# A change to a kernel

A Trainium2 kernel in raw Bass. Each change is traced through the code before it is run; then its result is given, and at the end why.

## The inputs

From the reference program:

~~~python
kernel_name = 'mk_gps_d1_gnn_r8_e02db2'
~~~

The reference program's inputs, by name, type and shape:

~~~text
x: float32 [6250, 256]
src: int32 [200000]
dst: int32 [200000]
edge_weight1: float32 [200000, 1]
L0_gnn_W_bases: float32 [256, 128]
L0_gnn_W_comb: float32 [256, 96]
L0_gnn_b_comb: float32 [96]
L0_gnn_conv_bias: float32 [256]
L0_gnn_gn_weight: float32 [256]
L0_gnn_gn_bias: float32 [256]
L0_gnn_gn_mean_scale: float32 [256]
L0_mix_t: float32 [4]
L0_mix_w_qkv: float32 [256, 384]
L0_mix_mem_kv: float32 [2, 4, 32, 4]
L0_mix_w_out: float32 [128, 256]
L0_mix_b_out: float32 [256]
L0_mix_g_out: float32 [256]
L0_mix_g_pre: float32 [256]
L0_ffn_Wr: float32 [256, 8]
L0_ffn_br: float32 [8]
L0_ffn_W1: float32 [8, 256, 256]
L0_ffn_b1: float32 [8, 256]
L0_ffn_g1: float32 [8, 256]
L0_ffn_be1: float32 [8, 256]
L0_ffn_m1: float32 [8, 256]
L0_ffn_v1: float32 [8, 256]
L0_ffn_W2: float32 [8, 256, 256]
L0_ffn_b2: float32 [8, 256]
L0_ffn_g2: float32 [8, 256]
L0_ffn_be2: float32 [8, 256]
L0_ffn_m2: float32 [8, 256]
L0_ffn_v2: float32 [8, 256]
L0_ffn_Wo: float32 [8, 256, 256]
L0_ffn_bo: float32 [8, 256]
~~~

## The kernel

This version passes the check below. Parts that the changes do not touch are left out, as marked.

~~~python
from contextlib import ExitStack
import concourse.bass as bass
from concourse import mybir
F32 = mybir.dt.float32
I32 = mybir.dt.int32
F32R = mybir.dt.float32r
ALU = mybir.AluOpType
ACT = mybir.ActivationFunctionType
AX = mybir.AxisListType
N = 6250
E = 200000
D = 256
P = 128
KD = D // P
NT = -(-N // P)
LAST = N - (NT - 1) * P
HEADS, BASES, AGGS = 8, 4, 3
F = D // HEADS
BF = BASES * F
KC = BASES * AGGS
CW = HEADS * KC
AH, AD, MEM = 4, 32, 4
HID = AH * AD
EX = 8
LN_EPS, GN_EPS, BN_EPS = 1e-5, 1e-5, 1e-3
BIG = 3.0e38
FAR = 1.0e9
U = 16
HW = U // 2
WIN = -(-E // (P * U))
T = WIN * U
RW = BF + 4
ST = AGGS * BF
FULL = E // T
REST = E - FULL * T
LB = 125
NB = E // LB
LP = 100
LC = NB // LP
PAIRS = NT // 2
PASS = PAIRS + 1
PLAIN = WIN - 3 * PASS
UNITS = 2 * PASS
SQ = 4
GT = 2
GN = GT * P
GROUPS = NT // GT
ROUNDS = EX + 1
L_START = 4
L3_START = 3 * GT
RING2 = 2
def done(n):
    return n + 1 + RING2
def free(n):
    return n + 1
class Chain:
    def __init__(self, eng, sem):
        self.eng, self.sem, self.base, self.n = eng, sem, 0, 0
    def __call__(self, ins):
        ins.then_inc(self.sem, 1)
        self.n += 1
        self.eng.wait_ge(self.sem, self.base + self.n)
    def mark(self, ins):
        ins.then_inc(self.sem, 1)
        self.n += 1
    def enter(self, i, per):
        self.start, self.per = self.base + self.n, per
        self.base, self.n = self.start + i * per, 0
    def leave(self, times):
        assert self.n == self.per, (self.n, self.per)
        self.base, self.n = self.start + times * self.per, 0
def as_f32(ap):
    return ap.bitcast(F32)
def bcast(ap, shape):
    return ap.broadcast_to(shape)
def program(nc, a, y, scratch):
    ctx = ExitStack()
    with ctx:
        def sb(name, shape, dt=F32):
            return ctx.enter_context(nc.sbuf_tensor(name, shape, dt))
        def sem(name):
            return ctx.enter_context(nc.semaphore(name))
        X = sb("X", [P, NT * D])
        X3 = X[:, :].rearrange("p (i d) -> p i d", d=D)
        sizes = {"R1": NT * D, "TB": NT * RW, "CB": NT * CW, "AUX": 3 * EX * KD * D}
        with ExitStack() as first_use:
            R1, TB, CB, AUX = [first_use.enter_context(nc.sbuf_tensor(n, [P, w], F32)) for n, w in sizes.items()]
        R1H, TBH, CBH, AUXH = [ctx.enter_context(nc.sbuf_tensor(n + "_rounded", [P, w], F32R)) for n, w in sizes.items()]
        H3 = R1[:, :].rearrange("p (i d) -> p i d", d=D)
        blk = R1[:, 0:NT * LB].bitcast(I32).rearrange("p (i j) -> p i j", j=LB)
        OH = -(-NT * LB // 64) * 64
        below = R1[:, OH:OH + NT * LB].rearrange("p (i j) -> p i j", j=LB)
# ... lines 93 to 98 left out
        GS = 2 * RW
# ... lines 100 to 106 left out
        dst_all = AUX[:, T + U:T + U + T + 2].bitcast(I32)
# ... lines 108 to 131 left out
        endsT = AUX[0:NT, o:o + P]
# ... lines 133 to 140 left out
        PRE = 2
        GR = 7
# ... lines 143 to 145 left out
        EWN = EX * KD * D
        EW = [AUX[:, n * EWN:(n + 1) * EWN] for n in range(3)]
        EWH, EWL = [[t[:, n * EWN:(n + 1) * EWN] for n in range(3)] for t in (R1H, AUXH)]
        EWP = [[t.rearrange("p (e k n) -> p e k n", e=EX, k=KD) for t in (EWH[n], EWL[n])] for n in range(3)]
        HB = 2 * 2 * KD * GN
# ... lines 151 to 153 left out
        acc = TB[:, o:o + 2 * GT * D].rearrange("p (b s n) -> p b s n", b=2, s=GT)
        assert o + 2 * GT * D <= NT * RW
        xg = CBH[:, 0:HB].rearrange("p (b q f) -> p b q f", b=2, q=2)
# ... lines 157 to 160 left out
        wT = CB[0:EX, o + 3 * D:o + 3 * D + GN]
# ... lines 162 to 165 left out
        node = sb("node", [P, NT], I32)
        lk = sb("lk", [LP, LC], I32)
        lo = sb("lo", [LP, LC], I32)
        hi = sb("hi", [LP, LC], I32)
        tabs = sb("tabs", [P, 24, NT])
        (hist, tot, incl, bf, cnt, ends, starts, edges, deg, dinv, has, nohas, mean, var, rstd,
         nmr, rn, opr, ta, tb_, tc, posf, one_nt, spare) = [tabs[:, n, :] for n in range(24)]
        bidx = sb("bidx", [P, NT], I32)
        pos = sb("pos", [P, NT], I32)
        bn6 = sb("bn6", [P, 2, 6])
        mv = sb("mv", [P, 2, 2])
        nrm = sb("nrm", [P, 8])
        esum = sb("esum", [P, 4 * AH])
        iw = sb("iw", [P, U], I32)
        wr = sb("wr", [P, KD, EX])
        bo = sb("bo", [EX, D])
        gpre = sb("gpre", [P, KD])
        rows = sb("rows", [P, 4, D])
        conv_b, gn_w, gn_b, gn_s = [rows[:, n, :] for n in range(4)]
        b_comb = sb("b_comb", [P, CW])
        b_r = sb("b_r", [P, EX])
        bnp = sb("bnp", [5 * EX * KD, 2, P])
# ... lines 188 to 196 left out
        nidx = sb("nidx", [P, 1], I32)
# ... lines 198 to 204 left out
        bank = [ctx.enter_context(nc.psum_tensor(f"bank{n}", [P, 512], F32)) for n in range(8)]
# ... lines 206 to 211 left out
        def row_of(v):
            return v.partition_broadcast(P)
        s_pad = sem("s_pad"); s_lk = sem("s_lk")
        XCH = 4
        s_x = [sem(f"s_x{n}") for n in range(XCH + 1)]
        s_runs = sem("s_runs"); s_w = sem("s_w"); s_wide = sem("s_wide")
        s_mask = sem("s_mask"); s_con = sem("s_con"); s_blk = sem("s_blk")
        s_oh = sem("s_oh"); s_hist = sem("s_hist"); s_hists = sem("s_hists"); s_pref = sem("s_pref"); s_bidx = sem("s_bidx")
        s_dve = sem("s_dve"); s_act = sem("s_act")
        s_step = sem("s_step"); s_q1 = sem("s_q1"); s_q2 = sem("s_q2")
        s_xs = sem("s_xs"); s_tr = sem("s_tr"); s_xt = sem("s_xt"); s_bs = sem("s_bs"); s_tb = sem("s_tb")
        s_xst = [sem("s_xst0"), sem("s_xst1")]
        s_e = sem("s_e"); s_eT = sem("s_eT"); s_eTs = sem("s_eTs"); s_ed = sem("s_ed"); s_sld = sem("s_sld")
# ... lines 225 to 236 left out
        s_nix = sem("s_nix"); s_en = sem("s_en"); s_dgw = sem("s_dgw"); s_Bw = sem("s_Bw")
# ... lines 238 to 246 left out
        CONST = 7
        block = ctx.enter_context(nc.Block())
        @block.sync
        def _(sp):
            with nc.allow_non_contiguous_dma(reason="one edge of each block"):
                sp.dma_start(lk[:, :], dst1.rearrange("(p c j) -> p c j", c=LC, j=LB)[:, :, LB - 1]).then_inc(s_lk, 16)
            tiles = (NT - 1) // XCH
            for n in range(XCH):
                sp.dma_start(X3[:, n * tiles:(n + 1) * tiles, :],
                             x_in[n * tiles * P:(n + 1) * tiles * P, :].rearrange("(i p) d -> p i d", p=P)).then_inc(s_x[n], 16)
            sp.wait_ge(s_pad, 5)
            sp.dma_start(X3[0:LAST, NT - 1, :], x_in[(NT - 1) * P:N, :]).then_inc(s_x[XCH], 16)
            even = FULL // 16 * 16
# ... lines 260 to 271 left out
            sp.dma_start(xtd[(NT - 1) * P:NT * P, :], xt[:, 0, :, :].rearrange("p k n -> p (k n)")).then_inc(s_xst[0], 16)
            sp.wait_ge(s_eTs, 1)
            sp.dma_start(e_d[1:NT * P + 1, :].rearrange("(i p) a -> i (p a)", p=P), endsT[:, :]).then_inc(s_ed, 16)
            sp.wait_ge(s_con, CONST)
            sp.dma_start(e_d[0:1, :], upto[1:2, 0:1]).then_inc(s_ed, 16)
            sp.wait_ge(s_ed, 32)
# ... lines 278 to 280 left out
            def window(w, loads=(None, None)):
                for h in range(2):
                    if loads[h]:
                        load_tile(*loads[h])
                    sp.wait_ge(s_max, w * U + (h + 1) * HW + U)
                    sp.wait_ge(s_sum, w * U + (h + 1) * HW + U)
                    for to, ring_, c in ((W_run[0], stm, BF), (W_run[1], sts, 2 * BF)):
                        sp.dma_start(to[:, bass.ds(w * (U * c) + h * HW * c, HW * c)],
                                     ring_[:, h * HW:(h + 1) * HW, :].rearrange("p a b -> p (a b)")).then_inc(s_out[h], 16)
            def load_tile(n, ti, h):
                sp.wait_ge(s_pu, free(n))
                sp.dma_start(xl[:, h, :, :].rearrange("p k n -> p (k n)"), xtd[bass.ds(ti * P, P), :]).then_inc(s_xl[h], 16)
# ... lines 293 to 306 left out
                window(w)
            sp.wait_ge(s_ph, done(NT - 1))
            for n, name in enumerate(("L0_ffn_W1", "L0_ffn_W2", "L0_ffn_Wo")):
                for k in range(KD):
                    sp.dma_start(EW[n].rearrange("p (e k n) -> p e k n", e=EX, k=KD)[:, :, k, :], a[name][:, k * P:(k + 1) * P, :].rearrange("e p n -> p e n")).then_inc(s_ew[n], 16)
            def store(g, b, n=GT):
                sp.wait_ge(s_acc, (g + 1) * (ROUNDS * GT) + GT)
                if n == GT:
                    sp.dma_start(y[bass.ds(g * GN, GN), :].rearrange("(s p) d -> p s d", p=P), acc[:, b, :, :]).then_inc(s_y[b], 16)
                else:
                    sp.dma_start(y[(NT - 1) * P:N, :], acc[0:LAST, b, 0, :]).then_inc(s_y[b], 16)
            store(0, 0)
            with sp.Fori(0, GROUPS // 2 - 1) as i:
# ... lines 320 to 326 left out
        def _(pool):
            pool.iota(iota[:, :], pattern=[[1, P]], base=0, channel_multiplier=0).then_inc(s_con, 1)
            pool.iota(node[:, :], pattern=[[P, NT]], base=0, channel_multiplier=1).then_inc(s_con, 1)
            pool.memset(ident[:, :], 0.0).then_inc(s_mask, 1)
            pool.memset(ones[:, :], 1.0).then_inc(s_con, 1)
            pool.wait_ge(s_con, 3)
            pool.wait_ge(s_mask, 1)
            pool.affine_select(out=upto[:, :], in_=ones[:, :], compare_op=ALU.is_ge, fill=0.0, base=0,
                               pattern=[[1, P]], channel_multiplier=-1).then_inc(s_con, 1)
            pool.affine_select(out=ident[:, :], in_=ident[:, :], compare_op=ALU.not_equal, fill=1.0, base=0,
                               pattern=[[-1, P]], channel_multiplier=1).then_inc(s_con, 1)
            pool.affine_select(out=ones_last[:, :], in_=ones[:, :], compare_op=ALU.is_ge, fill=0.0, base=LAST - 1,
                               pattern=[[0, P]], channel_multiplier=-1).then_inc(s_con, 1)
            pool.memset(TB3[:, :, BF + 1:RW], 0.0).then_inc(s_con, 1)
            for n, name in enumerate(("L0_gnn_conv_bias", "L0_gnn_gn_weight", "L0_gnn_gn_bias", "L0_gnn_gn_mean_scale")):
                pool.dma_start(rows[:, n, :], row_of(a[name])).then_inc(s_wide, 16)
            pool.dma_start(b_comb[:, :], row_of(a["L0_gnn_b_comb"])).then_inc(s_wide, 16)
            pool.dma_start(b_r[:, :], row_of(a["L0_ffn_br"])).then_inc(s_wide, 16)
            pool.wait_ge(s_bidx, 1)
            for i in range(NT):
                pool.indirect_dma_start(out=blk[:, i, :], out_offset=None, in_=dst_blocks,
                                        in_offset=bass.IndirectOffsetOnAxis(ap=bidx[:, i:i + 1], axis=0)).then_inc(s_blk, 16)
            pool.wait_ge(s_ed, 32)
            pool.wait_ge(s_nix, 1)
            pool.indirect_dma_start(out=col[:, 3:4], out_offset=None, in_=e_d[:, :],
                                    in_offset=bass.IndirectOffsetOnAxis(ap=nidx[:, 0:1], axis=0)).then_inc(s_en, 16)
            pool.wait_ge(s_tbl, 16)
            pool.dma_start(b_out, row_of(a["L0_mix_b_out"])).then_inc(s_wide, 16)
            pool.dma_start(g_out, row_of(a["L0_mix_g_out"])).then_inc(s_wide, 16)
            with pool.Fori(0, WIN) as w:
                for u in range(U):
# ... lines 358 to 363 left out
                    pool.indirect_dma_start(out=ring[:, u, 0:RW], out_offset=None, in_=tbl[:, :],
                                            in_offset=bass.IndirectOffsetOnAxis(ap=iw[:, u:u + 1], axis=0)).then_inc(s_g[u], 16)
            pool.wait_ge(s_iw, 2 * WIN + 2)
            pool.wait_ge(s_out[0], 32 * WIN + 32)
# ... lines 368 to 379 left out
            for i in range(NT):
                if i >= GR:
                    pool.wait_ge(s_pr, done(i - GR))
                for wd, c0, c1 in parts:
                    pool.indirect_dma_start(out=got[:, i % GR, c0:c1], out_offset=None, in_=wd[:, :],
                                            in_offset=bass.IndirectOffsetOnAxis(ap=pos[:, i:i + 1], axis=0)).then_inc(s_gf[i % GR], 16)
            for n in range(3):
                pool.wait_ge(s_wh, n + 1)
                pool.tensor_tensor(EWL[n], EW[n], as_f32(EWH[n]), ALU.subtract).then_inc(s_wl, 1)
        @block.scalar
        def _(act):
# ... lines 391 to 395 left out
            act.dma_start(wo[:, :], a["L0_mix_w_out"]).then_inc(s_w, 16)
            act.dma_start(wr[:, :, :], a["L0_ffn_Wr"].rearrange("(k p) n -> p k n", p=P)).then_inc(s_w, 16)
            act.dma_start(bo[:, :], a["L0_ffn_bo"]).then_inc(s_w, 16)
            for l in range(2):
                for n, name in enumerate(("b", "g", "be", "m", "v")):
# ... lines 401 to 407 left out
                act.sem_inc(s, RING2)
            act.sem_inc(s_h1, KD)
            act.sem_inc(s_h2, KD)
            act.wait_ge(s_q1, 1)
            act.activation(tb_, ta, ACT.Sqrt).then_inc(s_q2, 1)
            act.wait_ge(s_q1, 2)
            act.activation(tb_, ta, ACT.Sqrt).then_inc(s_q2, 1)
            def tile_a(n, i, h):
                act.wait_ge(s_tr, done(n))
                act.wait_ge(s_bs, free(n))
                act.wait_ge(s_xst[h], i * 16 + 16)
                act.activation(xt[:, h, :, :].rearrange("p k n -> p (k n)"), bank[5 * h][:, 0:D], ACT.Copy).then_inc(s_xt, 1)
            def tile_b(n, h):
                act.wait_ge(s_bs, done(n))
                act.activation(TB3[:, bass.ds(n, 1), 0:BF].rearrange("p a f -> p (a f)"), bank[1 + h][:, 0:BF], ACT.Copy).then_inc(s_tb, 1)
            with act.Fori(0, PAIRS) as i:
                for h in range(2):
                    tile_a(i * 2 + h, i, h)
                for h in range(2):
                    tile_b(i * 2 + h, h)
            tile_a(NT - 1, PAIRS, 0)
            tile_b(NT - 1, 0)
            act.wait_ge(s_q1, 3)
            act.activation(tb_, ta, ACT.Sqrt).then_inc(s_q2, 1)
            act.wait_ge(s_runs, 16 * 7)
            act.wait_ge(s_pad, 5)
            for h in range(2):
                act.copy(iw[:, h * HW:(h + 1) * HW], idx_all[:, h * HW:(h + 1) * HW]).then_inc(s_iw, 1)
            act.wait_ge(s_bnv, 1)
            act.activation(bnt[:, :, :].rearrange("p a b -> p (a b)"), bns[:, :, :].rearrange("p a b -> p (a b)"), ACT.Sqrt).then_inc(s_bnq, 1)
            def window(w, hook):
                for u in range(U):
                    act.wait_ge(s_g[u], w * 16 + 16)
                    act.activation(ring[:, u, RW:RW + BF], ring[:, u, 0:BF], ACT.Copy, scale=ring[:, u, BF:BF + 1]).then_inc(s_prod, 1)
                    if u % HW == HW - 1:
                        h = u // HW
                        act.copy(iw[:, h * HW:(h + 1) * HW], idx_all[:, bass.ds(w * U + U + h * HW, HW)]).then_inc(s_iw, 1)
                    if hook:
                        hook(u)
            def pass_c(n, h, s, last=False):
                R = LAST if last else P
                if s == 2:
                    act.wait_ge(s_pu, done(n + UNITS))
                    act.wait_ge(s_cx, free(n))
                    act.activation(vs[0:R, h, 0:HID], bank[5 + h][0:R, 0:HID], ACT.Copy, scale=rn[0:R, bass.ds(n, 1)])
                    act.wait_ge(s_kt, done(n))
                    act.activation(ek[0:R, h, :], kt[0:R, h, :], ACT.Exp).then_inc(s_ek, 2 if last else 1)
            def pass_d(i, u, m=2):
                if u == 4:
# ... lines 457 to 490 left out
            def h_out(n, b):
                act.wait_ge(s_ph, done(n))
                act.activation(H3[:, bass.ds(n, 1), :].rearrange("p a f -> p (a f)"), bank[1 + b][:, 0:D], ACT.Copy).then_inc(s_h, 1)
# ... lines 494 to 497 left out
            def square(n, b):
                act.wait_ge(s_hc, n + 1)
                act.wait_ge(s_vr, n + 1)
                act.activation(sq[:, b, :], H3[:, bass.ds(n, 1), :].rearrange("p a f -> p (a f)"), ACT.Square).then_inc(s_sq, 1)
# ... lines 502 to 507 left out
            def evac(l, g, e, w, m_bias):
                sL, sh = ((s_L1, s_h1), (s_L2, s_h2))[l]
                q = g * EX + e
                act.wait_ge(s_lo[l], q + 1)
                if l == 0:
                    act.wait_ge(s_L2, q * 2 + (L_START - 2))
                else:
                    act.wait_ge(s_L3, g * (ROUNDS * GT) + e * GT + (GT if e >= 2 else 0) + L3_START - 2 * GT)
                for m in range(KD):
                    act.wait_ge(sL, q * 2 + (m + 1 + L_START))
                    bias, scale = bnb[:, l, m_bias + m:m_bias + m + 1], bns[:, l, m_bias + m:m_bias + m + 1]
                    act.activation(hf[:, l, m * w:(m + 1) * w], bank[2 * l + m][:, 0:w], ACT.Relu, bias=bias, scale=scale).then_inc(sh, 1)
            def front_root(G, ng=GT):
                act.wait_ge(s_f1, G + 1)
                act.activation(ln[:, 1, 0:ng], ln[:, 0, 0:ng], ACT.Ln).then_inc(s_ln, 1)
                act.wait_ge(s_ln, G + 1)
                act.activation(ln[:, 2, 0:ng], ln[:, 1, 0:ng], ACT.Exp, scale=-0.5).then_inc(s_f2, 1)
            def front_out(G, gb, w=GN):
                act.wait_ge(s_f4, G + 1)
                act.activation(xg[:, gb, 0, 0:KD * w], bank[6][:, 0:KD * w], ACT.Copy).then_inc(s_f5, 1)
# ... lines 528 to 547 left out
            for n in range(3):
                act.wait_ge(s_ew[n], 16 * KD)
                act.wait_ge(s_bo, min(-(-(n + 1) * EWN // D), NT))
                act.activation(EWH[n], EW[n], ACT.Copy).then_inc(s_wh, 1)
            evac(0, 0, 0, GN, 0)
# ... lines 553 to 559 left out
        def _(pe):
# ... lines 561 to 566 left out
            pe.sem_inc(s_L3, L3_START)
            pe.wait_ge(s_con, CONST)
            pe.wait_ge(s_oh, 2)
            for c in range(LC):
                mm = pe.matmul(bank[3][:, 0:NT], oh_lo[:, c, :], oh_hi[:, c, :], start=(c == 0), stop=(c == LC - 1))
            mm.then_inc(s_hist, 1)
            pe.wait_ge(s_hists, 1)
            pe.matmul(bank[3][:, 64:64 + NT], upto[:, :], hist, start=True, stop=True)
            pe.matmul(bank[3][:, 128:128 + NT], ones[:, :], hist, start=True, stop=True).then_inc(s_pref, 1)
            pe.wait_ge(s_w, 16 * 20)
            def turn(n, h):
                pe.wait_ge(s_xs, done(n))
                pe.wait_ge(s_xt, free(n))
                for k in range(KD):
                    mm = pe.transpose(bank[5 * h][:, k * P:(k + 1) * P], xs[:, h, k * P:(k + 1) * P], ident[:, :])
                mm.then_inc(s_tr, 1)
            def base(n, h):
                pe.wait_ge(s_xt, done(n))
                pe.wait_ge(s_tb, free(n))
                for k in range(KD):
                    mm = pe.matmul(bank[1 + h][:, 0:BF], xt[:, h, k, :], wb[:, k, :], start=(k == 0), stop=(k == KD - 1))
                mm.then_inc(s_bs, 1)
            with pe.Fori(0, PAIRS) as i:
                for h in range(2):
                    turn(i * 2 + h, h)
                for h in range(2):
                    base(i * 2 + h, h)
            turn(NT - 1, 0)
            base(NT - 1, 0)
            pe.wait_ge(s_e, 1)
            pe.transpose(bank[3][0:NT, 0:P], ends, ident[:, :]).then_inc(s_eT, 1)
            pe.wait_ge(s_sld, 16)
            pe.transpose(bank[3][:, 128:128 + NT], startsT[:, :], ident[0:NT, 0:NT]).then_inc(s_sT, 1)
            for l in range(2):
                mm = pe.transpose(bank[4][:, l * P:l * P + 5 * EX * KD], bnp[:, l, :], ident[0:5 * EX * KD, 0:5 * EX * KD])
            mm.then_inc(s_bnT, 1)
            pe.wait_ge(s_dgw, 1)
            pe.matmul(bank[0][:, 0:P], ones[:, :], diag[:, :], start=True, stop=True).then_inc(s_Bw, 1)
            def unit(ps, i, h, parts, inc=1):
                pe.wait_ge(s_xl[h], i * 16 + 16 * (ps * (PAIRS if h else PASS) + 1))
                for to, c0, c1 in parts:
                    for k in range(KD):
                        mm = pe.matmul(bank[to + h][:, 0:c1 - c0], xl[:, h, k, :], wc[:, k, c0:c1], start=(k == 0), stop=(k == KD - 1))
                mm.then_inc(s_pu, inc)
            pe.wait_ge(s_tb, done(NT - 1))
            pe.wait_ge(s_mask, 3)
            with pe.Fori(0, PAIRS) as i:
                for h in range(2):
# ... lines 615 to 628 left out
            def ctx_mm(n, h, last=False):
                R = LAST if last else P
                pe.wait_ge(s_ek, done(n))
                pe.matmul(bank[3][:, 0:HID + 1], ek[0:R, h, :], vs[0:R, h, :], start=False, stop=last).then_inc(s_cx, 2 if last else 1)
            def kv(n, i, h, inc=1):
                pe.wait_ge(s_kt, free(n))
                pe.wait_ge(s_ek, free(n))
                unit(1, i, h, ((1, CW, CW + HID), (5, CW + HID, CW + 2 * HID)), inc)
# ... lines 637 to 652 left out
            def q_mm(i, m=2):
                for h in range(m):
                    unit(2, i, h, ((1, CW + 2 * HID, CW + 3 * HID),), 3 - m)
            def mix(i, m=2):
                pe.wait_ge(s_qn, i + 1)
                for h in range(m):
                    mm = pe.transpose(bank[4][:, h * P:(h + 1) * P], qn[:, h, :], ident[:, :])
                mm.then_inc(s_qT, 1)
                pe.wait_ge(s_qTc, i + 1)
                pe.wait_ge(s_mo, i + 1)
                for h in range(m):
                    mm = pe.matmul(bank[5 + h][:, 0:D], qT[:, h, :], m2[:, :], start=True, stop=True)
                mm.then_inc(s_mx, 1)
# ... lines 666 to 686 left out
            def add_up(n, b):
                pe.wait_ge(s_pr, done(n))
                pe.wait_ge(s_h, free(n))
                for k in (*range(2 * BASES), *range(2 * BASES + PRE, KC)):
                    mm = pe.matmul(bank[1 + b][:, 0:D], ident[:, :], prod[:, b, k, :], start=(k == 0), stop=(k == KC - 1))
                mm.then_inc(s_ph, 1)
            def sum_nodes(n, start=False, stop=False):
                pe.wait_ge(s_h, done(n))
                return pe.matmul(bank[3][:, 0:D], ones[:, :], H3[:, bass.ds(n, 1), :].rearrange("p a f -> p (a f)"), start=start, stop=stop)
# ... lines 696 to 706 left out
            def sum_squares(n, b, w, start=False, stop=False):
                pe.wait_ge(s_sq, done(n))
                pe.matmul(bank[4][:, 0:D], w, sq[:, b, :], start=start, stop=stop).then_inc(s_vr, 1)
# ... lines 710 to 717 left out
            PARTS = ((0, 0), (1, 0), (0, 1))
            def front_turn(G, w=GN):
                pe.wait_ge(s_f3, G + 1)
                for k in range(KD):
                    for s in range(w // P):
                        mm = pe.transpose(bank[6][:, k * w + s * P:k * w + (s + 1) * P], xf[:, s, k * P:(k + 1) * P], ident[:, :])
                mm.then_inc(s_f4, 1)
            def layer(l, g, e, gb, w):
                q = g * EX + e
# ... lines 727 to 732 left out
                for parts in (PARTS[:2], PARTS[2:]):
                    if l == 1 and parts == PARTS[2:]:
                        pe.wait_ge(s_lo[0], q + 2)
                    for m in range(KD):
# ... lines 737 to 742 left out
                        if parts == PARTS[2:]:
                            mm.then_inc(sL, 1)
            def layer3(g, e, w):
                q = g * EX + e
                if isinstance(g, int) and g == 0:
                    pe.wait_ge(s_wl, 3)
                pe.wait_ge(s_lo[1], q + 2)
                ng = w // P
                h2 = hid[1][:, e % 2, :, :]
                for s in range(ng):
                    pe.wait_ge(s_acc, g * (ROUNDS * GT) + (e * GT + s + 1))
                    for wp, xp in PARTS:
                        for k in range(KD):
                            mm = pe.matmul(bank[4 + s][:, 0:D], h2[:, xp, k * w + s * P:k * w + (s + 1) * P], EWP[2][wp][:, e, k, :],
                                           start=(wp == 0 and xp == 0 and k == 0), stop=(xp == 1 and k == KD - 1))
                    mm.then_inc(s_L3, 1 if ng == GT else GT)
            def router(g, gb, w):
                pe.wait_ge(s_wTc, g + 1)
                for s in range(w // P):
                    for part in range(2):
                        for k in range(KD):
                            mm = pe.matmul(bank[7][:, s * EX:(s + 1) * EX], as_f32(xg[:, gb, part, k * w + s * P:k * w + (s + 1) * P]), wr[:, k, :],
                                           start=(part == 0 and k == 0), stop=(part == 1 and k == KD - 1))
                mm.then_inc(s_lg, 1)
            def weights_out(g, gb, w):
                pe.wait_ge(s_ws, g + 1)
                for s in range(w // P):
                    mm = pe.transpose(bank[7][0:EX, s * P:(s + 1) * P], wsm[:, gb, s, :], ident[:, :])
                mm.then_inc(s_wT, 1)
            def bias_round(g, w):
                pe.wait_ge(s_wTc, g + 2)
                ng = w // P
                for s in range(ng):
                    pe.wait_ge(s_acc, g * (ROUNDS * GT) + (EX * GT + s + 1))
                    pe.matmul(bank[4 + s][:, 0:D], wT[:, s * P:(s + 1) * P], bo[:, :],
                              start=True, stop=True).then_inc(s_L3, 1 if ng == GT else GT)
            def first(g, gb, w):
                pe.wait_ge(s_f5, g + 1)
                pe.wait_ge(s_f6, g + 1)
                layer(0, g, 0, gb, w)
                router(g, gb, w)
# ... lines 784 to 809 left out
            bias_round(GROUPS, P)
        @block.vector
        def _(v):
            ch = Chain(v, s_dve)
            for s in (s_xs, s_kb, s_kt, s_pr):
                v.sem_inc(s, RING2)
            v.sem_inc(s_acc, GT)
            for h in range(2):
                v.sem_inc(s_lo[h], 1)
                v.sem_inc(s_out[h], 32)
                v.sem_inc(s_y[h], 16)
                v.sem_inc(s_xst[h], 16)
            v.memset(idx_all[96:P, REST:T + U], 0).then_inc(s_pad, 1)
            v.memset(idx_all[0:96, T:T + U], 0).then_inc(s_pad, 1)
            v.memset(dst_all[96:P, REST + 1:T + 1], -1).then_inc(s_pad, 1)
            v.memset(dst_all[0:1, 0:1], -1).then_inc(s_pad, 1)
            v.memset(X3[96:P, NT - 1, :], 0.0).then_inc(s_pad, 1)
            def inv_root(y, val, t):
                ch(v.tensor_tensor(t, y, y, ALU.mult))
                ch(v.tensor_tensor(t, t, val, ALU.mult))
                ch(v.tensor_scalar(t, t, -0.5, 1.5, ALU.mult, ALU.add))
                ch(v.tensor_tensor(y, y, t, ALU.mult))
            v.wait_ge(s_lk, 16)
            ch.mark(v.tensor_scalar(lo[:, :], lk[:, :], P - 1, None, ALU.bitwise_and))
            ch(v.tensor_scalar(hi[:, :], lk[:, :], 7, None, ALU.arith_shift_right))
            v.wait_ge(s_con, CONST)
            v.tensor_tensor(oh_lo, bcast(iota[0:LP, :].unsqueeze(1), [LP, LC, P]), bcast(lo[:, :].unsqueeze(2), [LP, LC, P]),
                            ALU.is_equal).then_inc(s_oh, 1)
# ... lines 838 to 847 left out
            ch(v.tensor_scalar(bf, bf, float(NB - 1), None, ALU.min))
            v.tensor_copy(bidx[:, :], bf).then_inc(s_bidx, 1)
            def stats(n):
                ch.mark(v.bn_stats(bn_x[:, bass.ds(n, 1), :].rearrange("p a f -> p (a f)"), X3[:, bass.ds(n, 1), :].rearrange("p a f -> p (a f)")))
# ... lines 852 to 866 left out
            ch(v.scalar_tensor_tensor(out=var, in0=tc, scalar=0.25, in1=var, op0=ALU.mult, op1=ALU.add))
            v.tensor_scalar(ta, var, LN_EPS, None, ALU.add).then_inc(s_q1, 1)
            v.wait_ge(s_q2, 1)
            ch(v.reciprocal(rstd, tb_))
            inv_root(rstd, ta, tc)
            ch(v.scalar_tensor_tensor(out=nmr, in0=mean, scalar=-1.0, in1=rstd, op0=ALU.mult, op1=ALU.mult))
            ch(v.tensor_tensor(tc, rstd, rstd, ALU.mult))
            ch(v.tensor_scalar(opr, rstd, 1.0, None, ALU.add))
            v.scalar_tensor_tensor(out=ta, in0=var, scalar=float(D), in1=tc, op0=ALU.mult, op1=ALU.mult).then_inc(s_q1, 1)
            def norm(n, h):
                v.wait_ge(s_tr, free(n))
                v.tensor_scalar(xs[:, h, :], X3[:, bass.ds(n, 1), :].rearrange("p a f -> p (a f)"), rstd[:, bass.ds(n, 1)], nmr[:, bass.ds(n, 1)],
                                ALU.mult, ALU.add).then_inc(s_xs, 1)
            with v.Fori(0, PAIRS) as i:
                for h in range(2):
                    norm(i * 2 + h, h)
            norm(NT - 1, 0)
            v.wait_ge(s_q2, 2)
            ch(v.tensor_scalar(tb_, tb_, 1e-12, None, ALU.max))
            ch(v.reciprocal(rn, tb_))
            ch(v.tensor_scalar(rn, rn, float(D) ** 0.5, None, ALU.mult))
            v.wait_ge(s_runs, 16 * 7)
            ch(v.tensor_tensor(con, dst_all[:, 1:T + 1], dst_all[:, 0:T], ALU.is_equal))
            ch(v.tensor_copy(col[:, 0:1], con[:, 0:1]))
            ch(v.memset(con[:, 0:1], 0.0))
            ch(v.tensor_scalar(neg, con, 1.0, BIG, ALU.subtract, ALU.mult))
            ch(v.tensor_tensor(col[:, 1:2], dst_all[:, 1:2], dst_all[:, T:T + 1], ALU.is_equal))
            ch(v.tensor_tensor(col[:, 1:2], col[:, 1:2], col[:, 0:1], ALU.mult))
            v.tensor_scalar(diag[:, :], ident[:, :], col[:, 1:2], None, ALU.mult).then_inc(s_dgw, 1)
            v.tensor_scalar(nidx[:, :], dst_all[:, 1:2], 1.0, None, ALU.add).then_inc(s_nix, 1)
            v.wait_ge(s_blk, 16 * NT)
            ch(v.tensor_tensor(below, blk, bcast(node[:, :].unsqueeze(2), [P, NT, LB]), ALU.is_le))
            ch(v.tensor_reduce(cnt, below, AX.X, ALU.add))
            v.scalar_tensor_tensor(out=ends, in0=bf, scalar=float(LB), in1=cnt, op0=ALU.mult, op1=ALU.add).then_inc(s_e, 1)
            v.wait_ge(s_eT, 1)
            v.tensor_copy(endsT[:, :], bank[3][0:NT, 0:P]).then_inc(s_eTs, 1)
            v.wait_ge(s_sT, 1)
            ch(v.tensor_copy(starts, bank[3][:, 128:128 + NT]))
            ch(v.tensor_tensor(edges, ends, starts, ALU.subtract))
            ch(v.tensor_scalar(deg, edges, 1.0, None, ALU.add))
            v.tensor_copy(ta, deg).then_inc(s_q1, 1)
            v.wait_ge(s_q2, 3)
            ch(v.reciprocal(dinv, tb_))
            inv_root(dinv, deg, tc)
            v.wait_ge(s_tb, done(NT - 1))
            ch(v.tensor_copy(TB3[:, :, BF:BF + 1].rearrange("p i a -> p (i a)"), dinv))
            v.sem_inc(s_dv, 1)
            ch(v.tensor_scalar(has, edges, 1.0, None, ALU.min))
            ch(v.tensor_scalar(nohas, has, 1.0, BIG, ALU.subtract, ALU.mult))
            ch(v.tensor_scalar(posf, ends, 1.0, 0.0, ALU.subtract, ALU.max))
            ch(v.tensor_copy(pos[:, :], posf))
            v.wait_ge(s_w, 16 * 20)
            for k in range(KD):
                v.tensor_scalar(wc[:, k, CW:CW + 3 * HID], wc[:, k, CW:CW + 3 * HID], gpre[:, k:k + 1], None, ALU.mult).then_inc(s_mask, 1)
            v.wait_ge(s_bnT, 1)
            for l in range(2):
                ch(v.tensor_copy(bnT[:, l, :], bank[4][:, l * P:l * P + 5 * EX * KD]))
            bp = [bnT[:, :, n * EX * KD:(n + 1) * EX * KD] for n in range(5)]
            ch(v.tensor_scalar(bp[4], bp[4], BN_EPS, None, ALU.add))
            v.tensor_copy(bns[:, :, :], bp[4]).then_inc(s_bnv, 1)
            v.wait_ge(s_bnq, 1)
# ... lines 928 to 954 left out
            def window(w, hook):
                for u in range(U):
# ... lines 957 to 961 left out
                    v.scalar_tensor_tensor(out=stm[:, u, :], in0=stm[:, pv, :], scalar=neg[:, bass.ds(w * U + u, 1)],
                                           in1=ring[:, u, 0:BF], op0=ALU.add, op1=ALU.max).then_inc(s_max, 1)
                    v.wait_ge(s_sum, w * U + U + u)
                    v.scalar_tensor_tensor(out=sts[:, u, :].rearrange("p (a b) -> p a b", a=2),
# ... lines 966 to 971 left out
            def pass_b(n, h, s, last=False):
                R = LAST if last else P
                if s == 2:
                    v.wait_ge(s_pu, done(n))
                    ch(v.scalar_tensor_tensor(out=M[0:R, :], in0=bank[1 + h][0:R, CW:CW + HID], scalar=rn[0:R, bass.ds(n, 1)],
                                              in1=M[0:R, :], op0=ALU.mult, op1=ALU.max))
                if s == 4:
                    v.tensor_tensor(CB3[:, bass.ds(n, 1), :].rearrange("p a f -> p (a f)"), bank[1 + h][:, 0:CW], b_comb[:, :],
                                    ALU.add).then_inc(s_kb, 2 if last else 1)
# ... lines 981 to 1000 left out
            def pass_c(n, h, s, last=False):
                R = LAST if last else P
                if s == 0:
                    v.wait_ge(s_pu, done(n + UNITS))
                    v.wait_ge(s_ek, free(n))
                    v.scalar_tensor_tensor(out=kt[0:R, h, :], in0=bank[1 + h][0:R, 0:HID], scalar=rn[0:R, bass.ds(n, 1)], in1=Mb[0:R, :],
                                           op0=ALU.mult, op1=ALU.subtract).then_inc(s_kt, 2 if last else 1)
# ... lines 1008 to 1104 left out
            def center(n):
                h = H3[:, bass.ds(n, 1), :].rearrange("p a f -> p (a f)")
                v.tensor_tensor(h, h, gnc[:, :], ALU.add).then_inc(s_hc, 1)
# ... lines 1108 to 1118 left out
            GB = 4
            def block_out_tiles(n0, count):
                def h_x(j):
                    return [t[:, bass.ds(n0 + j, 1), :].rearrange("p a f -> p (a f)") for t in (H3, X3)]
# ... lines 1123 to 1133 left out
            def front(G, step, gb, w=GN, tiles_ready=None):
# ... lines 1135 to 1158 left out
                if step == (3, 3):
                    v.wait_ge(s_dve, ch.base + ch.n)
                    ch.mark(v.tensor_tensor(y, y, t, ALU.mult))
                if step == (4, 0):
                    v.wait_ge(s_dve, ch.base + ch.n)
                    ch.mark(v.scalar_tensor_tensor(out=ln[:, 4, 0:ng], in0=mv[:, 0:ng, 0:1].rearrange("p s a -> p (s a)"), scalar=-1.0,
                                                   in1=y, op0=ALU.mult, op1=ALU.mult))
                if step == (4, 1):
                    v.wait_ge(s_dve, ch.base + ch.n)
                    for n in range(ng):
                        m = v.tensor_scalar(xf[:, n, :], X3[:, bass.ds(G * GT + n, 1), :].rearrange("p a f -> p (a f)"), ln[:, 2, n:n + 1], ln[:, 4, n:n + 1],
                                            ALU.mult, ALU.add)
                    m.then_inc(s_f3, 1)
                if step == (5, 3):
                    v.wait_ge(s_f5, G + 1)
                    v.tensor_tensor(xg[:, gb, 1, 0:KD * w], bank[6][:, 0:KD * w], as_f32(xg[:, gb, 0, 0:KD * w]), ALU.subtract).then_inc(s_f6, 1)
            def softmax(g, step, gb, ng):
                b3 = [P, ng, EX]
# ... lines 1177 to 1180 left out
                if step == (0, 1):
                    v.wait_ge(s_dve, ch.base + ch.n)
                    ch(v.tensor_reduce(rsm[:, 0, 0:ng], lg[:, 0:ng, :], AX.X, ALU.max))
                    v.tensor_tensor(lg[:, 0:ng, :], lg[:, 0:ng, :], bcast(rsm[:, 0, 0:ng].unsqueeze(2), b3), ALU.subtract).then_inc(s_lm, 1)
                if step == (1, 0):
                    v.wait_ge(s_le, g + 1)
                    ch(v.tensor_reduce(rsm[:, 1, 0:ng], lg[:, 0:ng, :], AX.X, ALU.add))
                    ch.mark(v.reciprocal(rsm[:, 0, 0:ng], rsm[:, 1, 0:ng]))
                if step == (1, 1):
                    v.wait_ge(s_dve, ch.base + ch.n)
                    v.tensor_tensor(wsm[:, gb, 0:ng, :], lg[:, 0:ng, :], bcast(rsm[:, 0, 0:ng].unsqueeze(2), b3), ALU.mult).then_inc(s_ws, 1)
            def split(l, g, e, w):
                v.wait_ge((s_h1, s_h2)[l], g * (2 * EX) + (2 * e + 2 + KD))
                v.tensor_copy(hid[l][:, e % 2, 0, 0:KD * w], hf[:, l, 0:KD * w]).then_inc(s_up[l], 1)
                v.wait_ge(s_up[l], g * EX + (e + 1))
                v.tensor_tensor(hid[l][:, e % 2, 1, 0:KD * w], hf[:, l, 0:KD * w], as_f32(hid[l][:, e % 2, 0, 0:KD * w]),
                                ALU.subtract).then_inc(s_lo[l], 1)
            def add_tile(g, gb, e, s, ng):
                if s >= ng:
                    return
                r = g * (ROUNDS * GT) + (e * GT + s)
                inc = 1 if ng == GT else GT
                v.wait_ge(s_L3, r + inc + L3_START)
                out, ps = acc[:, gb, s, :], bank[4 + s][:, 0:D]
                v.wait_ge(s_acc, r + 1)
                if e == 0:
                    x1 = X3[:, bass.ds(g * GT + s, 1), :].rearrange("p a f -> p (a f)")
                    v.scalar_tensor_tensor(out=out, in0=ps, scalar=wsm[:, gb, s, 0:1], in1=x1, op0=ALU.mult, op1=ALU.add).then_inc(s_acc, inc)
                elif e < EX:
                    v.scalar_tensor_tensor(out=out, in0=ps, scalar=wsm[:, gb, s, e:e + 1], in1=out, op0=ALU.mult, op1=ALU.add).then_inc(s_acc, inc)
                else:
                    v.tensor_tensor(out, out, ps, ALU.add).then_inc(s_acc, inc)
            def group(g, gb, w, w_before, w_next, prev_stores):
                ng = w // P
                for e in range(EX):
                    def between(place):
                        softmax(g, (e, place), gb, ng)
                        if w_next:
                            front(g + 1, (e, place), 1 - gb, w_next)
                    if e + 1 < EX:
                        split(0, g, e + 1, w)
                    elif w_next:
                        split(0, g + 1, 0, w_next)
                    between(0)
                    if e == 1 and w_before:
                        for s in range(GT):
                            add_tile(g - 1, 1 - gb, EX, s, w_before // P)
                    split(1, g, e, w)
                    between(1)
                    if e == 1:
                        v.wait_ge(s_ws, g + 1)
                        v.wait_ge(s_y[gb], prev_stores + 16)
                    for s in range(GT):
                        if e > 0:
# ... lines 1235 to 1260 left out
_INS = ["x", "src", "dst", "L0_gnn_W_bases", "L0_gnn_W_comb", "L0_gnn_b_comb", "L0_gnn_conv_bias", "L0_gnn_gn_weight",
# ... lines 1262 to 1264 left out
def kernel(**inputs):
# ... lines 1266 to 1271 left out
    for name in _INS:
        arr = _np.ascontiguousarray(inputs[name])
        arrays[f"in_{name}"] = arr
        aps[name] = nc.dram_tensor(f"in_{name}", arr.shape, _mybir.dt.from_np(arr.dtype), kind="ExternalInput").ap()
    out = nc.dram_tensor("out_y", (N, D), F32, kind="ExternalOutput").ap()
    scratch = {
        "tbl": nc.dram_tensor("scratch_table", (NT * P, RW), F32, kind="Internal").ap(),
        "xtd": nc.dram_tensor("scratch_xt", (NT * P, D), F32, kind="Internal").ap(),
        "maxes": nc.dram_tensor("scratch_maxes", (P * T, BF), F32, kind="Internal").ap(),
        "sums": nc.dram_tensor("scratch_sums", (P * T, 2 * BF), F32, kind="Internal").ap(),
        "ends": nc.dram_tensor("scratch_ends", (NT * P + 1, 1), F32, kind="Internal").ap(),
# ... lines 1283 to 1287 left out
~~~

## The check

Each version is built for the chip and then run in the instruction-level simulator with its race detector on. The run must end, and the outputs must be finite and agree with the reference within bounds. A version can fail by a data race, a semaphore race, a deadlock, NaN or inf, wrong values, a read of memory that it has not written, or a refusal by the build. The simulator fills memory that was never written with NaN and refuses most reads of bytes that still belong to an earlier tile.

## Change 1, to the kernel above

~~~diff
--- before.py
+++ after.py
@@ -169,7 +169,7 @@
         hi = sb("hi", [LP, LC], I32)
         tabs = sb("tabs", [P, 24, NT])
         (hist, tot, incl, bf, cnt, ends, starts, edges, deg, dinv, has, nohas, mean, var, rstd,
-         nmr, rn, opr, ta, tb_, tc, posf, one_nt, spare) = [tabs[:, n, :] for n in range(24)]
+         nmr, rn, opr, ta, tb_, tc, posf, one_nt, tnorm) = [tabs[:, n, :] for n in range(24)]
         bidx = sb("bidx", [P, NT], I32)
         pos = sb("pos", [P, NT], I32)
         bn6 = sb("bn6", [P, 2, 6])
@@ -411,7 +411,7 @@
             act.wait_ge(s_q1, 1)
             act.activation(tb_, ta, ACT.Sqrt).then_inc(s_q2, 1)
             act.wait_ge(s_q1, 2)
-            act.activation(tb_, ta, ACT.Sqrt).then_inc(s_q2, 1)
+            act.activation(tnorm, ta, ACT.Sqrt).then_inc(s_q2, 1)
             def tile_a(n, i, h):
                 act.wait_ge(s_tr, done(n))
                 act.wait_ge(s_bs, free(n))
@@ -420,12 +420,15 @@
             def tile_b(n, h):
                 act.wait_ge(s_bs, done(n))
                 act.activation(TB3[:, bass.ds(n, 1), 0:BF].rearrange("p a f -> p (a f)"), bank[1 + h][:, 0:BF], ACT.Copy).then_inc(s_tb, 1)
-            with act.Fori(0, PAIRS) as i:
-                for h in range(2):
-                    tile_a(i * 2 + h, i, h)
+            for h in range(2):
+                tile_a(h, 0, h)
+            with act.Fori(0, PAIRS - 1) as i:
                 for h in range(2):
                     tile_b(i * 2 + h, h)
+                    tile_a(i * 2 + (2 + h), i + 1, h)
+            tile_b(NT - 3, 0)
             tile_a(NT - 1, PAIRS, 0)
+            tile_b(NT - 2, 1)
             tile_b(NT - 1, 0)
             act.wait_ge(s_q1, 3)
             act.activation(tb_, ta, ACT.Sqrt).then_inc(s_q2, 1)
@@ -586,12 +589,15 @@
                 for k in range(KD):
                     mm = pe.matmul(bank[1 + h][:, 0:BF], xt[:, h, k, :], wb[:, k, :], start=(k == 0), stop=(k == KD - 1))
                 mm.then_inc(s_bs, 1)
-            with pe.Fori(0, PAIRS) as i:
-                for h in range(2):
-                    turn(i * 2 + h, h)
+            for h in range(2):
+                turn(h, h)
+            with pe.Fori(0, PAIRS - 1) as i:
                 for h in range(2):
                     base(i * 2 + h, h)
+                    turn(i * 2 + (2 + h), h)
+            base(NT - 3, 0)
             turn(NT - 1, 0)
+            base(NT - 2, 1)
             base(NT - 1, 0)
             pe.wait_ge(s_e, 1)
             pe.transpose(bank[3][0:NT, 0:P], ends, ident[:, :]).then_inc(s_eT, 1)
@@ -877,15 +883,25 @@
                 v.wait_ge(s_tr, free(n))
                 v.tensor_scalar(xs[:, h, :], X3[:, bass.ds(n, 1), :].rearrange("p a f -> p (a f)"), rstd[:, bass.ds(n, 1)], nmr[:, bass.ds(n, 1)],
                                 ALU.mult, ALU.add).then_inc(s_xs, 1)
-            with v.Fori(0, PAIRS) as i:
-                for h in range(2):
-                    norm(i * 2 + h, h)
-            norm(NT - 1, 0)
-            v.wait_ge(s_q2, 2)
-            ch(v.tensor_scalar(tb_, tb_, 1e-12, None, ALU.max))
-            ch(v.reciprocal(rn, tb_))
-            ch(v.tensor_scalar(rn, rn, float(D) ** 0.5, None, ALU.mult))
+            def count(t0, t1):
+                v.wait_ge(s_blk, 16 * t1)
+                ch(v.tensor_tensor(below[:, t0:t1, :], blk[:, t0:t1, :], bcast(node[:, t0:t1].unsqueeze(2), [P, t1 - t0, LB]), ALU.is_le))
+                ch(v.tensor_reduce(cnt[:, t0:t1], below[:, t0:t1, :], AX.X, ALU.add))
+            parts = 4
+            per = PAIRS // parts
+            for c in range(parts):
+                with v.Fori(c * per, (c + 1) * per) as i:
+                    for h in range(2):
+                        norm(i * 2 + h, h)
+                if c == parts - 1:
+                    norm(NT - 1, 0)
+                count(c * per * 2, (c + 1) * per * 2 if c < parts - 1 else NT)
+            v.scalar_tensor_tensor(out=ends, in0=bf, scalar=float(LB), in1=cnt, op0=ALU.mult, op1=ALU.add).then_inc(s_e, 1)
+            v.wait_ge(s_eT, 1)
+            v.tensor_copy(endsT[:, :], bank[3][0:NT, 0:P]).then_inc(s_eTs, 1)
             v.wait_ge(s_runs, 16 * 7)
+            v.tensor_scalar(nidx[:, :], dst_all[:, 1:2], 1.0, None, ALU.add).then_inc(s_nix, 1)
+            v.wait_ge(s_pad, 5)
             ch(v.tensor_tensor(con, dst_all[:, 1:T + 1], dst_all[:, 0:T], ALU.is_equal))
             ch(v.tensor_copy(col[:, 0:1], con[:, 0:1]))
             ch(v.memset(con[:, 0:1], 0.0))
@@ -893,13 +909,6 @@
             ch(v.tensor_tensor(col[:, 1:2], dst_all[:, 1:2], dst_all[:, T:T + 1], ALU.is_equal))
             ch(v.tensor_tensor(col[:, 1:2], col[:, 1:2], col[:, 0:1], ALU.mult))
             v.tensor_scalar(diag[:, :], ident[:, :], col[:, 1:2], None, ALU.mult).then_inc(s_dgw, 1)
-            v.tensor_scalar(nidx[:, :], dst_all[:, 1:2], 1.0, None, ALU.add).then_inc(s_nix, 1)
-            v.wait_ge(s_blk, 16 * NT)
-            ch(v.tensor_tensor(below, blk, bcast(node[:, :].unsqueeze(2), [P, NT, LB]), ALU.is_le))
-            ch(v.tensor_reduce(cnt, below, AX.X, ALU.add))
-            v.scalar_tensor_tensor(out=ends, in0=bf, scalar=float(LB), in1=cnt, op0=ALU.mult, op1=ALU.add).then_inc(s_e, 1)
-            v.wait_ge(s_eT, 1)
-            v.tensor_copy(endsT[:, :], bank[3][0:NT, 0:P]).then_inc(s_eTs, 1)
             v.wait_ge(s_sT, 1)
             ch(v.tensor_copy(starts, bank[3][:, 128:128 + NT]))
             ch(v.tensor_tensor(edges, ends, starts, ALU.subtract))
@@ -912,6 +921,9 @@
             ch(v.tensor_copy(TB3[:, :, BF:BF + 1].rearrange("p i a -> p (i a)"), dinv))
             v.sem_inc(s_dv, 1)
             ch(v.tensor_scalar(has, edges, 1.0, None, ALU.min))
+            ch(v.tensor_scalar(rn, tnorm, 1e-12, None, ALU.max))
+            ch(v.reciprocal(rn, rn))
+            ch(v.tensor_scalar(rn, rn, float(D) ** 0.5, None, ALU.mult))
             ch(v.tensor_scalar(nohas, has, 1.0, BIG, ALU.subtract, ALU.mult))
             ch(v.tensor_scalar(posf, ends, 1.0, 0.0, ALU.subtract, ALU.max))
             ch(v.tensor_copy(pos[:, :], posf))
~~~

### Trace

1. The hunks, in order.
- `spare` (row 23 of `tabs`) is renamed `tnorm`.
- ACT: the second Sqrt writes `tnorm` instead of `tb_`.
- ACT: `tile_a`/`tile_b` are software-pipelined over `xt`, banks 0/5 and 1/2, with `s_tr`, `s_bs`, `s_xst`, `s_xt`, `s_tb`.
- PE: `turn`/`base` get the matching order.
- Vector: norms are cut into four loops. After each comes `count(t0, t1)` on `blk`, `below`, `cnt` with wait `s_blk >= 16 * t1`. `ends`, `endsT` and `nidx` move earlier. `wait_ge(s_q2, 2)` goes, and a `wait_ge(s_pad, 5)` is added.
- Vector: the old count block is removed.
- Vector: `rn` is computed later, from `tnorm`.

2. Constants. NT = 49, LAST = 106, PAIRS = 24, RING2 = 2, `done(n)` = n+3, `free(n)` = n+1, `per` = 6. WIN = 98, T = 1568, FULL = 127, REST = 864.

3. Does `tnorm` have one writer before its read? ACT writes it after `s_q1 >= 2`. Vector reads it in `tensor_scalar(rn, tnorm, ...)` after `wait_ge(s_q2, 3)`. The third `s_q2` increment comes from an ACT instruction after the `tnorm` one, and the Trainium skill (PSUM page) calls the ScalarE queue strict FIFO. The bytes are ready. Row 23 was called `spare`, and no printed line uses it otherwise.

4. With the wait on `s_q2 >= 2` gone, may Vector overwrite `ta` while ACT still reads it? `v.tensor_copy(ta, deg)` follows `wait_ge(s_sT, 1)` and `wait_ge(s_eT, 1)`. PE signals `s_eT` after `base(NT - 1, 0)`, which waited `s_xt >= 51`. ACT raises `s_xt` after the second Sqrt in its FIFO. The order holds. `tb_` is rewritten by the third Sqrt only after `s_q1 >= 3`, long after `reciprocal(rstd, tb_)` closed through `ch`.

5. Do the pipelines of ACT and PE meet? The PE order is t0 t1 b0 t2 b1 t3. The ACT order is a0 a1 b0 a2 b1 a3.
- First trip: base 0 needs `s_xt >= 3`, given by a0. turn 2 needs `s_xs >= 5` and `s_xt >= 3`, both reachable. tile_a(2) needs `s_tr >= 5` and `s_bs >= 3`, the latter from base 0. tile_b(0) needs `s_bs >= 3`.
- Middle, i = 10: base 20 needs `s_xt >= 23` and `s_tb >= 21`. turn 22 needs `s_xt >= 23`. tile_a(22) needs `s_bs >= 23`, which is base 20.
- Last, i = 22: b44 t46 b45 t47, then `base(NT - 3, 0)` = 46, turn 48, base 47 in slot 1, base 48 in slot 0. The slots match parity.
No cycle appears.

6. `xt` slot reuse: `tile_a(i * 2 + (2 + h), i + 1, h)` waits `s_xst[h] >= (i+1)*16 + 16`. With the initial 16 this is exactly i+1 earlier stores of that slot, as before for tile 2(i+1)+h. Each such store must land before the next write of the slot, so this count is unambiguous. The SP loop that stores is left out and not altered.

7. Bank overlap: `turn` writes bank 0 or 5 after `s_xt >= n+1`, meaning tile n-2 was evacuated. `base` writes bank 1 or 2 after `s_tb >= n+1`, meaning tile n-2 was copied. Bank 3 is written at `s_eT`, after `s_e`. Vector's earlier bank 3 reads precede `bidx`. Closed.

8. Vector norms: 0..5, 6..11, 12..17, 18..23, then tile 48. All 49 tiles are covered. The counts cover [0,12), [12,24), [24,36), [36,49). `ch` increments by constants outside the loops, so its base is right. `parts` and `per` are local to the vector function; no earlier printed vector line uses an outer value.

9. Could the interleaving deadlock? count 0 waits for Pool's gathers, which wait only on `s_bidx`, raised by Vector before the norms. Pool reaches the gathers after constants and broadcasts. No engine that Pool needs is waiting on a norm there.

10. Is `blk` present when each count reads it? Pool runs `for i in range(NT): pool.indirect_dma_start(out=blk[:, i, :], ...).then_inc(s_blk, 16)`. It has no wait inside the loop, so all 49 gathers can be in flight, all on the one semaphore. The old code waited for 16 * 49 = 784, the full total, which only complete arrival can reach. The new code waits for 192, then 384, then 576, then 784.

11. Can 192 be met otherwise than by gathers 0..11? Each gather contributes up to sixteen separate +1 writes from engines that finish independently. The Trainium skill (DMA page) says that two DMAs in flight sharing one semaphore let an intermediate wait pass before the earlier one has landed, because the later one's engines fill the count. For example, 15 increments from gather 11 and 1 from gather 12 also give 192, with one share of `blk[:, 11, :]` still missing. Then `below[:, 0:12, :]` reads bytes that a DMA is still writing.

12. Does another line close this? Nothing between the gathers waits, and norms 0..11 order nothing about Pool's DMAs. Being on one queue is no help: the same page says DMAs through the same engine are not ordered in their writes. The rest of the kernel uses a semaphore per slot (`s_g[u]`, `s_gf[i % GR]`, `s_x[n]`) or waits for full totals (`s_w` 320, `s_runs` 112, `s_ed` 32). The suspicion stands for 192, 384 and 576. Only 784 is sound.

13. `nidx` now reads `dst_all[:, 1:2]` after `s_runs >= 112`, before the new `s_pad` wait. The padding memsets touch column 0 of partition 0 and columns from 865 on. Column 1 is untouched, so this is closed. Pool needs `s_nix` only after `s_ed >= 32`, which depends on the earlier `s_eTs`, so no cycle arises.

14. `below` is now written while norms and turns run. It lies in `R1` from OH = 6144. Where `xs` and `xt` lie is in left-out lines, so overlap cannot be judged here.

15. Weighing. Pipelining, `tnorm`, `nidx` and `rn` close. The fault met first is the partial wait `s_blk >= 192`, which increments of different unordered gathers can satisfy. It is present regardless of timing as an ambiguous wait, and its data consequence is a possible stale read of `blk`. The forecast is a semaphore race reported on `s_blk`, with a data race on `blk` as the alternative description.

Verdict before the run: it fails with a semaphore race (chance of passing: 8 in 100).

### Result

The version failed with a semaphore race.

~~~text
SemaphoreRace: DVE (I-5210) waits for semaphore $112 s_blk >= 192, which can be met by Pool (I-516) (incremented it to 16), Pool (I-519) (incremented it to 32), Pool (I-522) (incremented it to 48), Pool (I-525) (incremented it to 64), Pool (I-528) (incremented it to 80), Pool (I-531) (incremented it to 96), Pool (I-534) (incremented it to 112), Pool (I-537) (incremented it to 128), Pool (I-540) (incremented it to 144), Pool (I-543) (incremented it to 160), Pool (I-546) (incremented it to 176), Pool (I-549) (incremented it to 192) and also by Pool (I-621) (incremented it to 576), Pool (I-624) (incremented it to 592), Pool (I-627) (incremented it to 608), Pool (I-630) (incremented it to 624), Pool (I-633) (incremented it to 640), Pool (I-636) (incremented it to 656), Pool (I-639) (incremented it to 672), Pool (I-642) (incremented it to 688), Pool (I-645) (incremented it to 704), Pool (I-64
~~~

## Trying a fix

Step 11 found it: the message's DVE wait `s_blk >= 192` is `count(0, 12)`. Pool I-516 to I-549 are gathers 0 to 11; I-621, which reaches 576, is gather 35. The cut list continues with later gathers. The waits for 384 and 576 share the slip.

~~~diff
--- before.py
+++ after.py
@@ -216,5 +216,6 @@
         s_x = [sem(f"s_x{n}") for n in range(XCH + 1)]
         s_runs = sem("s_runs"); s_w = sem("s_w"); s_wide = sem("s_wide")
-        s_mask = sem("s_mask"); s_con = sem("s_con"); s_blk = sem("s_blk")
+        BLKS = 4
+        s_mask = sem("s_mask"); s_con = sem("s_con"); s_blk = [sem(f"s_blk{n}") for n in range(BLKS)]
         s_oh = sem("s_oh"); s_hist = sem("s_hist"); s_hists = sem("s_hists"); s_pref = sem("s_pref"); s_bidx = sem("s_bidx")
         s_dve = sem("s_dve"); s_act = sem("s_act")
@@ -346,5 +347,5 @@
             for i in range(NT):
                 pool.indirect_dma_start(out=blk[:, i, :], out_offset=None, in_=dst_blocks,
-                                        in_offset=bass.IndirectOffsetOnAxis(ap=bidx[:, i:i + 1], axis=0)).then_inc(s_blk, 16)
+                                        in_offset=bass.IndirectOffsetOnAxis(ap=bidx[:, i:i + 1], axis=0)).then_inc(s_blk[min(i // (PAIRS // BLKS * 2), BLKS - 1)], 16)
             pool.wait_ge(s_ed, 32)
             pool.wait_ge(s_nix, 1)
@@ -884,9 +885,9 @@
                 v.tensor_scalar(xs[:, h, :], X3[:, bass.ds(n, 1), :].rearrange("p a f -> p (a f)"), rstd[:, bass.ds(n, 1)], nmr[:, bass.ds(n, 1)],
                                 ALU.mult, ALU.add).then_inc(s_xs, 1)
-            def count(t0, t1):
-                v.wait_ge(s_blk, 16 * t1)
+            def count(c, t0, t1):
+                v.wait_ge(s_blk[c], 16 * (t1 - t0))
                 ch(v.tensor_tensor(below[:, t0:t1, :], blk[:, t0:t1, :], bcast(node[:, t0:t1].unsqueeze(2), [P, t1 - t0, LB]), ALU.is_le))
                 ch(v.tensor_reduce(cnt[:, t0:t1], below[:, t0:t1, :], AX.X, ALU.add))
-            parts = 4
+            parts = BLKS
             per = PAIRS // parts
             for c in range(parts):
@@ -896,5 +897,5 @@
                 if c == parts - 1:
                     norm(NT - 1, 0)
-                count(c * per * 2, (c + 1) * per * 2 if c < parts - 1 else NT)
+                count(c, c * per * 2, (c + 1) * per * 2 if c < parts - 1 else NT)
             v.scalar_tensor_tensor(out=ends, in0=bf, scalar=float(LB), in1=cnt, op0=ALU.mult, op1=ALU.add).then_inc(s_e, 1)
             v.wait_ge(s_eT, 1)
~~~

Each part gets its own semaphore: 12, 12, 12 and 13 gathers give 192, 192, 192 and 208, exactly the full totals waited for, so no other gather can fill a count. Three semaphores are added. The risks are a left-out use of `s_blk` as a single semaphore, and an overlap hidden by the first fault, likely of `below` or `endsT` with storage placed in left-out lines. The printed orders of ACT and PE close, so passing is more likely. Chance of passing: 80 in 100.

The patched version passed the check.

The patched version passed, which bears out the shared `s_blk` as the fault; it was not run on a chip. The patch cures it: each `count` waits for the full total of its own part, and the first three counts stay between the loops of norms, with the fourth after the last norm, as in the change. It gives up three more semaphores and no overlap. The run tested the four parts together, so no part is proven alone. No other printed wait needs mending.

## Why change 1 failed

The deciding rule is on the Trainium skill's DMA page: a semaphore shared by DMAs in flight can reach an intermediate value on the later DMAs' engine completions, so only the full total shows that all the data has landed. Before the change, the single wait for `16 * NT` protected every read of `blk`. By the DMA page a chip could compare stale `blk` rows and get a wrong `cnt`; not run.

The trace in hindsight. The forecast of the trace was right. Steps 10 to 12 decided it, and they hold. The first run reports only the wait for 192; those for 384 and 576 follow by the same rule and were not separately reported. Step 4 closed the dropped `s_q2` wait by a chain through PE and ACT; the patched version keeps that wait out and passes, though no run tests the point alone. Step 7's remark on earlier bank 3 reads and step 6's store loop rest on left-out lines. Step 8 gives the loop's pair indices as norms: with two norms to each index the four loops run norms 0 to 11, 12 to 23, 24 to 35 and 36 to 47, and its conclusion that all 49 tiles are covered stands. Step 14 stayed open on the left-out lines; the patched version leaves `below` where it was, and the check reported no overlap.

To carry over. When one wait for a full DMA total is split into waits for partial totals, check whether later DMAs on the same semaphore can already be in flight. An increment that the wait does not count is safe if it is ordered after the wait, or after the increments that the wait counts. Where it is ordered after neither, give each part its own semaphore, waited to its full count, or hold the later DMAs back until one of these orders exists.
